# A change to a kernel

A Trainium2 kernel in raw Bass. Each change is traced through the code before it is run; then its result is given, and at the end why.

## The inputs

From the reference program:

~~~python
kernel_name = 'mk_recurrent_d1_jaxref_r8_e7a584'
_drawn_inputs = setup_inputs
def setup_inputs(seed: int=0):
    np.random.seed(seed)
    _w = jnp.asarray
    def _L0_attn_setup():
        import jax, jax.numpy as jnp
        import numpy as np
        DIM = 512
        N_HEADS = 32
        HEAD_DIM = DIM // N_HEADS
        key = jax.random.key(seed)
        k0, k1, k2, k3, k4 = jax.random.split(key, 5)
        B, T = (2, 256)
        x = jax.random.normal(k0, (B, T, DIM), dtype=jnp.float32)
        s = 1.0 / np.sqrt(DIM)
        wq = jax.random.normal(k1, (DIM, DIM), dtype=jnp.float32) * s
        wk = jax.random.normal(k2, (DIM, HEAD_DIM), dtype=jnp.float32) * s
        wv = jax.random.normal(k3, (DIM, HEAD_DIM), dtype=jnp.float32) * s
        wo = jax.random.normal(k4, (DIM, DIM), dtype=jnp.float32) * s
        return {'x': x, 'wq': wq, 'wk': wk, 'wv': wv, 'wo': wo}
    _L0_attn_in = _L0_attn_setup()
    def _L0_ffn_setup():
        import jax, jax.numpy as jnp
        import numpy as np
        THRESHOLD = 3.0
        def _ste_quant_rows(a):
            scale = jnp.max(jnp.abs(a), axis=-1, keepdims=True) / 127.0
            scale = jnp.maximum(scale, 1e-08)
            q = jnp.clip(jnp.round(a / scale), -127.0, 127.0) * scale
            return a + jax.lax.stop_gradient(q - a)
        def _linear8bit(x, W, b):
            col_max = jnp.max(jnp.abs(x), axis=tuple(range(x.ndim - 1)))
            outlier = col_max > THRESHOLD
            x_in = jnp.where(outlier, 0.0, x)
            x_out = jnp.where(outlier, x, 0.0)
            y = _ste_quant_rows(x_in) @ _ste_quant_rows(W).T
            y = y + x_out @ W.T + b
            return y
        key = jax.random.key(seed)
        k1, k2, k3, k4, k5 = jax.random.split(key, 5)
        dim1, dim2 = (512, 2048)
        x = jax.random.normal(k1, (4, 256, dim1), dtype=jnp.float32)
        W1 = jax.random.normal(k2, (dim2, dim1), dtype=jnp.float32) * 0.02
        b1 = jax.random.normal(k3, (dim2,), dtype=jnp.float32) * 0.01
        W2 = jax.random.normal(k4, (dim1, dim2), dtype=jnp.float32) * 0.02
        b2 = jax.random.normal(k5, (dim1,), dtype=jnp.float32) * 0.01
        return {'x': x, 'W1': W1, 'b1': b1, 'W2': W2, 'b2': b2}
    _L0_ffn_in = _L0_ffn_setup()
    _d = {'L0_attn_x': _L0_attn_in['x'], 'L0_attn_wq': _L0_attn_in['wq'], 'L0_attn_wk': _L0_attn_in['wk'], 'L0_attn_wv': _L0_attn_in['wv'], 'L0_attn_wo': _L0_attn_in['wo'], 'L0_ffn_W1': _L0_ffn_in['W1'], 'L0_ffn_b1': _L0_ffn_in['b1'], 'L0_ffn_W2': _L0_ffn_in['W2'], 'L0_ffn_b2': _L0_ffn_in['b2']}
    _x0 = _d['L0_attn_x']
    _d['L0_attn_x'] = jax.random.normal(jax.random.fold_in(jax.random.key(seed), 1), (4, 512, 512), dtype=_x0.dtype)
    del _x0
    return _d
def setup_inputs(seed=0):
    import zlib
    import numpy as np
    out = dict(_drawn_inputs(seed))
    spreads = {}
    factors = {'L0_ffn_b1': 64.0, 'L0_ffn_b2': 62.185}
    for name, (base, spread) in spreads.items():
        noise = np.random.default_rng([zlib.crc32(name.encode()), seed]).standard_normal(out[name].shape)
        drawn = base * np.exp(spread * noise) if base else spread * noise
        out[name] = jnp.asarray(drawn.astype(out[name].dtype))
    for name, factor in factors.items():
        out[name] = (out[name] * factor).astype(out[name].dtype)
    return out
~~~

## The kernel

This version passes the check below. Parts that the changes do not touch are left out, as marked.

~~~python
from contextlib import ExitStack
import concourse.bass as bass
from concourse import mybir
ALU = mybir.AluOpType
ACT = mybir.ActivationFunctionType
AX_X = mybir.AxisListType.X
F32 = mybir.dt.float32
F32R = mybir.dt.float32r
BF16 = mybir.dt.bfloat16
P = 128
BANK = 512
LN_EPS = 1e-5
# ... lines 13 to 15 left out
MAGIC = 12582912.0
SPARE, RUN, STEP = 100, 5, 2.0 ** 25
def block_layernorm_attention_ffn(nc, x, wq, wk, wv, wo, W1, b1, W2, b2, out):
    B, T, D = x.shape
    HD = wk.shape[1]
    H = D // HD
    F = W1.shape[0]
    N = B * T
    KT = D // P
    NT = N // P
    QT = T // P
    FT = F // P
    HPF = P // HD
    U = B * KT
    NPAIR = HPF // 2
# ... lines 31 to 39 left out
    w1q_d = nc.dram_tensor("w1_rounded_scratch", (2, P, D), F32, kind="Internal").ap()
    w2p_d = nc.dram_tensor("w2_parts_scratch", (FT, 2, P, D), F32, kind="Internal").ap()
    with ExitStack() as whole:
        def sem(name):
            return whole.enter_context(nc.semaphore(name))
        def sb_in(ctx):
            return lambda name, shape, dt=F32: ctx.enter_context(nc.sbuf_tensor(name, shape, dt))
        sb = sb_in(whole)
        ps = whole.enter_context(nc.psum_tensor("ps", [P, 8, BANK], F32))
        ident = sb("ident", [P, P])
        magic_row = sb("magic_row", [P, D])
        inlier_row = sb("inlier_row", [P, D])
        b1_col = sb("b1_col", [P, FT])
        big_h = sb("big_h", [P, KT, N], F32R)
        big_l = sb("big_l", [P, KT, N], F32R)
# ... lines 55 to 57 left out
        ob = sb("projected_rows", [P, 2, D])
        w1t_0 = sb("w1t_first", [P, D])
# ... lines 60 to 63 left out
        sa = sb_in(attn_ctx)
        woh = sa("woh", [P, KT, D], F32R)
        wol = sa("wol", [P, KT, D], F32R)
        km = sa("km", [P, B, 2, T], F32R)
        ks = sa("ks", [P, B, 2, T], F32R)
        vones = sa("vones", [P, B, QT, 2 * HD])
        stack = [sa("stack0", [P, NPAIR, T], F32R)]
        later_q = sa("later_q", [P, P])
        def fill_spare(i):
            spare = slice(6 * HD, P)
# ... lines 74 to 94 stand in the diff
        sd = sp_("sd", [P, NT])
        rstd = sp_("rstd", [P, NT])
        nt_ = sp_("newton", [P, NT])
        shift = sp_("shift", [P, NT])
# ... lines 99 to 109 stand in the diff
        s_wload = {n: sem(f"{n}_loaded") for n in ("wo", "wkv", "b1")}
        s_wq = sem("wq_loaded")
        s_wkvz = sem("wkv_zeroed")
        s_pool = sem("pool_step")
        s_const = sem("constants_ready")
        s_dve = sem("dve_step")
# ... lines 116 to 120 left out
        s_pa = sem("a_bank_full")
        s_pah = sem("a_bank_high_taken")
        s_paf = sem("a_bank_free")
        s_tl = sem("rows_low_ready")
        s_wh = sem("weights_high_ready")
        s_wl = sem("weights_low_ready")
        s_qkv = sem("qkv_issued")
        s_magc = sem("column_magic_ready")
        s_z = sem("spare_rows_filled")
        s_kz = sem("later_keys_marked")
        s_ks = sem("score_keys_ready")
        s_sq = [[sem(f"stack{i}_queries{hp}") for hp in range(NPAIR)] for i in range(3)]
        def stack_queries(sp, u):
            b, f = divmod(u, KT)
            tok = slice(T * b, T * (b + 1))
            for hp in range(NPAIR):
                src = slice(2 * HD * hp, 2 * HD * (hp + 1))
                for n, part in enumerate((big_h, big_l, big_h)):
# ... lines 139 to 155 stand in the diff
            return rows[:, :, :].rearrange("p k (o n) -> p k o n", o=1).broadcast_to([P, KT, 6, HD])
        def tiles_of(part):
            if part < 2:
                return slice(QT // 2 * part, QT // 2 * (part + 1))
# ... lines 160 to 165 stand in the diff
                def load_rows(g):
                    if g == 0:
# ... lines 168 to 180 left out
                for g in range(B):
# ... lines 182 to 184 left out
                    if g + 2 <= B:
                        sp.wait_ge(s_xns, 16 * (g + 1))
                        sp.wait_ge(s_pa, a_at[("t", g, KT - 1)] + 1)
                        if g + 2 < B:
                            load_rows(g + 2)
                        else:
                            sp.dma_start(wo_in, wo.rearrange("(k p) n -> p k n", p=P)).then_inc(s_wload["wo"], 16)
                    if g == 1:
                        sp.wait_ge(s_paf, a_at[("q", 0, 0)] + 1)
                        stack_queries(sp, 0)
# ... lines 195 to 205 stand in the diff
                nc.gpsimd.affine_select(out=ident[:, :], in_=ident[:, :], compare_op=ALU.is_equal, fill=0.0,
                                        base=0, pattern=[[-1, P]], channel_multiplier=1).then_inc(s_const, 1)
                scale = float(HD) ** -0.5
# ... lines 209 to 216 stand in the diff
                    step(nc.gpsimd.affine_select(out=band[:, :], in_=band[:, :], compare_op=ALU.is_ge,
                                                 fill=0.0, base=-lo, pattern=[[0, 1]], channel_multiplier=1))
                    step(nc.gpsimd.affine_select(out=band[:, :], in_=band[:, :], compare_op=ALU.is_ge,
# ... lines 220 to 222 left out
                nc.gpsimd.memset(vones[:, :, :, :], 1.0).then_inc(s_const, 1)
                nc.gpsimd.memset(ones_b[:, :], 1.0)
                pool.wait_ge(s_const, 1)
                nc.gpsimd.tensor_copy(ident_b[:, :], ident[:, :]).then_inc(s_const, 1)
                def steps_along(tile, values):
# ... lines 228 to 232 left out
                    step(nc.gpsimd.affine_select(out=tile[:, :], in_=tile[:, :], compare_op=ALU.is_ge, fill=0.0,
                                                 base=-SPARE, pattern=[[0, P]], channel_multiplier=1))
                steps_along(later_q, [STEP ** -s for s in range(RUN)] + [0.0])
# ... lines 236 to 254 stand in the diff
                def deviation(part):
                    act.wait_ge(s_ve, part + 1)
                    r = tiles_of(part)
                    nc.scalar.activation(sd[:, r], ve[:, r], ACT.Sqrt).then_inc(s_sd, 1)
                def normalize(g):
                    act.wait_ge(s_sh, g + 1)
                    for i in range(QT * g, QT * (g + 1) if g else QT // 2):
                        rows = xa[:, i % (2 * QT), :]
                        nc.scalar.activation(rows, rows, ACT.Identity, bias=shift[:, i:i + 1],
                                             scale=rstd[:, i:i + 1]).then_inc(s_xn, 1)
# ... lines 265 to 277 left out
                for kind, g, k in a_order:
                    if kind == "t":
# ... lines 280 to 282 left out
                        if g == 0 and k == KT - 1:
                            for w in range(KT // 2, KT):
                                nc.scalar.copy(wqh[:, w, :], wq_in[w]).then_inc(s_wh, 1)
                        if k == KT - 1 and g + 1 < B:
                            deviation(g + 2)
                    if kind == "kv":
                        n = a_at[("kv", g, 0)]
# ... lines 290 to 305 stand in the diff
                def step(ins):
                    steps[0] += 1
                    ins.then_inc(s_dve, 1)
                    dve.wait_ge(s_dve, steps[0])
                def layernorm(part):
# ... lines 311 to 328 left out
                    if part != 1:
                        nc.vector.scalar_tensor_tensor(out=shift[:, r], in0=mv[:, r, 0], scalar=-1.0, in1=rstd[:, r],
                                                       op0=ALU.mult, op1=ALU.mult).then_inc(s_sh, 1)
                    else:
                        dve.wait_ge(s_xn, QT // 2)
                        for i in range(QT // 2, QT):
                            nc.vector.tensor_scalar(xa[:, i, :], xa[:, i, :], mv[:, i, 0:1], rstd[:, i:i + 1],
                                                    ALU.subtract, ALU.mult).then_inc(s_xn, 1)
# ... lines 337 to 346 stand in the diff
                weight_low(wkvl[:, :, 7 * HD:P], wv_in[:, :, :], wkvh[:, :, 7 * HD:P], 2)
                for k in range(KT // 2):
                    weight_low(wql[:, k, :], wq_in[k], wqh[:, k, :], 3 + k)
                for kind, g, k in a_order:
                    n = a_at[(kind, g, k)]
                    if kind == "t":
                        dve.wait_ge(s_pah, high_at[("t", g, k)] + 1)
                        if g >= 2:
                            dve.wait_ge(s_qkv, g - 1)
                        nc.vector.tensor_tensor(xtl[g % 2][:, k, :], ps[:, n % 8, :],
                                                xth[g % 2][:, k, :].bitcast(F32), ALU.subtract).then_inc(s_tl, 1)
                        if g == 0 and k == KT - 1:
                            for w in range(KT // 2, KT):
                                weight_low(wql[:, w, :], wq_in[w], wqh[:, w, :], 3 + w)
# ... lines 361 to 387 stand in the diff
                                              ).then_inc(s_paf, 1)
                    if kind == "b1":
                        dve.wait_ge(s_pa, n + 1)
                        nc.vector.tensor_copy(b1_col[:, :], ps[:, n % 8, 0:FT]).then_inc(s_paf, 1)
                        dve.wait_ge(s_const, ALL_READY)
                        step(nc.vector.tensor_reduce(colm[:, :], colmax[:, :, :], AX_X, ALU.max))
                        step(nc.vector.tensor_scalar(magc[:, :], colm[:, :], THRESHOLD, MAGIC, ALU.is_le,
                                                     ALU.mult))
                        for c in range(KT):
# ... lines 397 to 408 stand in the diff
                def bank(use):
                    n = a_at[use]
                    if n >= 8:
# ... lines 412 to 425 stand in the diff
                    dst = bank((kind, g, k))
                    if kind == "t":
                        if g == 0:
                            if k:
                                continue
                            for j in range(QT):
                                pe.wait_ge(s_xn, j + 1)
                                for f in range(KT):
                                    last = nc.tensor.transpose(ps[:, f, P * j:P * (j + 1)], xa[:, j, P * f:P * (f + 1)],
                                                               ident[:, :])
                                    if j == QT - 1:
                                        last.then_inc(s_pa, 1)
# ... lines 438 to 443 left out
                        last.then_inc(s_pa, 1)
                    if kind == "kv":
                        if g == 0:
                            pe.wait_ge(s_wkvz, 2)
                            pe.wait_ge(s_wl, 2)
                        three(dst, lambda k: wkvh[:, k, :], lambda k: wkvl[:, k, :],
                              lambda k: xh[:, k, :], lambda k: xl[:, k, :],
                              ready=KT * g + 1).then_inc(s_pa, 1)
                    if kind == "q":
                        c = slice(P * k, P * (k + 1))
                        three(dst, lambda k: wqh[:, k, c], lambda k: wql[:, k, c],
# ... lines 455 to 461 stand in the diff
                            if j == QT - 2:
                                last.then_inc(s_qkv, 1)
                        last.then_inc(s_pa, 1)
# ... lines 465 to 480 stand in the diff
        ta = sa("ta", [P, T // 32, 32])
        tb = sa("tb", [P, T // 32, 32])
        rec = sa("rec", [P, 2, T // 32])
# ... lines 484 to 489 left out
        tail_rows = sa("tail_rows", [P, 2, D])
        w1_rec = sa("w1_rec", [P, 2])
        xs = sa("xs", [P, 3])
        MAXB, STB, PVB, MISCB = (0, 1, 2), (3, 4, 5), 6, 7
# ... lines 494 to 496 left out
        PIECES = [[(0, True, 0, 2)], [(1, False, 0, 2), (1, True, 0, 2)], [(2, False, 0, 2)],
                  [(2, True, 0, 2), (3, True, 0, 2)], [(3, False, 0, 1)], [(3, False, 1, 1)]]
        BANKS = [(0, 0, 1), (0, 1, 1), (0, 2, 1), (0, 3, 1), (1, 0, 1), (1, 1, 1), (1, 2, 1), (1, 3, 1),
                 (2, 0, 2), (2, 2, 2), (3, 0, 4)]
        NB = len(BANKS)
# ... lines 502 to 548 left out
        STEPS = CH * (U + 3) + LAG
        PV_AT = {11: (0, 0), 16: (0, 1), 22: (1, 0), 27: (1, 1)}
# ... lines 551 to 556 stand in the diff
        EVENLY = (3, 7, 12, 16)
        PROJECT_AT = spread_over([(j, EVENLY) for j in range(QT)])
# ... lines 559 to 569 left out
        def projected(g, after=0):
# ... lines 571 to 586 left out
        def tail_tile(g, after=0):
# ... lines 588 to 607 left out
        def ring_free(engine, use):
            if use:
                kind, i = use
# ... lines 611 to 623 left out
        with nc.Block() as block:
# ... lines 625 to 630 left out
            def quantize_x(dve, i, part):
                if part == 0:
# ... lines 633 to 635 left out
                    nc.vector.tensor_reduce(xs[:, 0:1], xm[:, :], AX_X, ALU.max,
                                            apply_absolute_value=True).then_inc(s_xst, 1)
# ... lines 638 to 644 left out
                if part == 3:
                    dve.wait_ge(s_xst, 3 * i + 3)
                    nc.vector.scalar_tensor_tensor(out=xm[:, :], in0=xi[:, :], scalar=xs[:, 0:1],
                                                   in1=magic_row[:, :], op0=ALU.mult,
                                                   op1=ALU.add).then_inc(s_xt, 1)
            @block.sync
            def _(sp):
# ... lines 652 to 657 stand in the diff
                        sp.wait_ge(s_z, u + 1)
                    sp.wait_ge(s_mh, u + 1)
# ... lines 660 to 706 left out
            def _(pool):
# ... lines 708 to 715 stand in the diff
                            pool.wait_ge(s_xes, 16 * u)
                        nc.gpsimd.tensor_tensor(xm[:, :], xi[:, :], inlier_row[:, :],
                                                ALU.mult).then_inc(s_xm, 1)
                    u = unit_at(g, XROUND_AT)
                    if u >= 0:
                        pool.wait_ge(s_xt, u + 1)
                        nc.gpsimd.tensor_tensor(xm[:, :], xm[:, :], magic_row[:, :],
                                                ALU.subtract).then_inc(s_xr, 1)
                    if unit_at(g, W1_ROUND_AT) == U - 1:
                        pool.wait_ge(s_w1m, 1)
                        nc.gpsimd.tensor_tensor(w1t_0[:, :], w1t_0[:, :], magic_row[:, :],
                                                ALU.subtract).then_inc(s_w1r, 1)
# ... lines 728 to 735 left out
                    if u >= 0:
                        pool.wait_ge(s_ah, u + 1)
                        nc.gpsimd.tensor_tensor(attended(big_l, u), tb[:, :, :].rearrange("p a b -> p (a b)"),
                                                attended(big_h, u).bitcast(F32), ALU.subtract).then_inc(s_al, 1)
                    u, s_ = scored(g)
                    p, i = divmod(s_, NB)
                    if u >= 0 and s_ < 2 * NB and i + 1 in KT_END:
                        kt = KT_END.index(i + 1)
                        pool.wait_ge(s_exp, 2 * NB * u + NB * p + KT_END[kt])
# ... lines 745 to 747 left out
                        nc.gpsimd.affine_select(out=d, in_=d, compare_op=ALU.is_ge, fill=0.0, base=0,
                                                pattern=[[0, NPAIR], [1, P]],
# ... lines 750 to 762 stand in the diff
                        o = P_OFF[kt] + h0 * w
                        nc.scalar.activation(probs[p][:, o:o + nh * w], ps[:, STB[n % NST], 0:nh * w],
# ... lines 765 to 771 left out
                    if u >= 0:
                        act.wait_ge(s_xr, u + 1)
                        nc.scalar.mul(xm[:, :], xm[:, :], xs[:, 1:2]).then_inc(s_xe, 1)
# ... lines 775 to 792 left out
            def _(dve):
                steps = [0]
                def step(ins, wait=True):
                    steps[0] += 1
                    ins.then_inc(s_d2, 1)
                    if wait:
                        dve.wait_ge(s_d2, steps[0])
# ... lines 800 to 820 left out
                for g in range(STEPS):
                    if g < CH * U:
# ... lines 823 to 831 left out
                        else:
                            qt, _, p0, npar = PIECES[m][0]
# ... lines 834 to 854 left out
                    if unit_at(g, W1_SCALE_AT) == U - 1:
                        dve.wait_ge(s_w1n[0], 16)
                        nc.vector.tensor_reduce(w1_rec[:, 0:1], xi[:, :], AX_X, ALU.max,
                                                apply_absolute_value=True).then_inc(s_w1st, 1)
# ... lines 859 to 867 left out
                    if unit_at(g, W2_SCALE_AT) == U - 1:
                        dve.wait_ge(s_w2p, 16)
                        nc.vector.tensor_reduce(cst[:, 2:3], probs[0][:, 0:F], AX_X, ALU.max,
                                                apply_absolute_value=True).then_inc(s_w2st, 1)
# ... lines 872 to 876 left out
                    if unit_at(g, W1_LOW_AT) == U - 1:
                        dve.wait_ge(s_w1hi, 1)
                        dve.wait_ge(s_sm[(U - 1) % 3], 16 * ((U - 1) // 3 + 1))
                        nc.vector.tensor_tensor(flat[1], ps[:, STB[0], :], flat[0].bitcast(F32),
                                                ALU.subtract).then_inc(s_w1lo, 1)
                    if maximized(g, 0) >= 0:
# ... lines 883 to 887 left out
                        nc.vector.tensor_copy(high.bitcast(F32R), whole).then_inc(s_rh, 1)
                        dve.wait_ge(s_rh, u + 1)
# ... lines 890 to 898 stand in the diff
                        pe.wait_ge(s_sq[u % 3][hp], 16 * 3 * (u // 3 + 1))
                    bank, before = ring_at["p", n]
                    ring_free(pe, before)
                    bank, o = ps[:, bank, :], 0
                    for qt, own, p0, npar in PIECES[m]:
                        rows = slice(0, P if own else 6 * HD)
# ... lines 905 to 914 left out
                def scores(u, s):
                    p, i = divmod(s, NB)
                    kt, h0, nh = BANKS[i]
                    w = T - P * kt
# ... lines 919 to 924 stand in the diff
                                           ks[:, u // KT, p, P * kt:P * (kt + 1)],
# ... lines 926 to 931 stand in the diff
                        pe.wait_ge(s_msk, masked_count(u, p, kt))
                        w = T - P * kt
                        for j in range(NPAIR):
                            o = P_OFF[kt] + j * w
                            ins = nc.tensor.matmul(ps[32 * j:32 * j + 32, PVB, P * kt:T],
                                                   vones[:, u // KT, kt, :], probs[p][:, o:o + w],
                                                   start=(kt == 0), stop=(kt == QT - 1))
                    ins.then_inc(s_pv, 1)
                def misc_bank(use):
                    before = [o for o in misc[:misc_at[use]] if bank_of(o) == bank_of(use)]
                    if before:
                        kind, i, j = before[-1]
# ... lines 944 to 964 left out
                def maxima(u):
# ... lines 966 to 972 left out
                    for qt in range(QT):
                        last = nc.tensor.transpose(dst[0:2 * HPF, P * qt:P * (qt + 1)],
                                                   row_hl[:, u % 2, qt, :, :].rearrange("p n h -> p (n h)"),
                                                   ident[:, :])
                    last.then_inc(s_mt, 1)
# ... lines 978 to 983 stand in the diff
                    for at, (p, group) in PV_AT.items():
                        if unit_at(g, at) >= 0:
# ... lines 986 to 1052 left out
        HB, SQ = 4, 32
# ... lines 1054 to 1134 left out
        with nc.Block() as block:
# ... lines 1136 to 1143 left out
            def _(sp):
# ... lines 1145 to 1159 left out
                def load_w1_turned(f):
                    sp.wait_ge(s_w1k[f % 2], X_LOADED + 16 * (f // 2))
                    for b in range(HB):
                        rows = w1q_d[f % 2, :, :].rearrange("(a i) (b n) -> b i a n", a=HB, b=HB)[b]
# ... lines 1164 to 1758 left out
~~~

## The check

Each version is built for the chip and then run in the instruction-level simulator with its race detector on. The run must end, and the outputs must be finite and agree with the reference within bounds. A version can fail by a data race, a semaphore race, a deadlock, NaN or inf, wrong values, a read of memory that it has not written, or a refusal by the build. The simulator fills memory that was never written with NaN and refuses most reads of bytes that still belong to an earlier tile.

## Change 1, to the kernel above

~~~diff
--- before.py
+++ after.py
@@ -74,21 +74,27 @@
             return nc.gpsimd.tensor_copy(stack[i][spare, :, :].rearrange("r h (j k) -> r (h j) k", k=P),
                                          later_q[spare, :].rearrange("r (o k) -> r o k", o=1)
                                          .broadcast_to([P - 6 * HD, NPAIR * QT, P]))
+        cols = sa("cols", [P, 4])
+        later_k = sa("later_k", [P, P])
+        ones_b = sa("ones_b", [P, P], BF16)
+        until_scored = ExitStack()
+        su = sb_in(until_scored)
+        wqh = su("wqh", [P, KT, D], F32R)
+        wql = su("wql", [P, KT, D], F32R)
+        xth = [su(f"xth{i}", [P, KT, BANK], F32R) for i in range(2)]
+        xtl_1 = su("xtl1", [P, KT, BANK], F32R)
         prep = ExitStack()
         sp_ = sb_in(prep)
+        xtl = [sp_("xtl0", [P, KT, BANK], F32R), xtl_1]
         ident_b = sp_("ident_b", [P, P], BF16)
-        ones_b = sp_("ones_b", [P, P], BF16)
         xa = sp_("xa", [P, 2 * QT, D])
         wk_in = sp_("wk_in", [P, KT, HD])
         wv_in = sp_("wv_in", [P, KT, HD])
-        wqh = sp_("wqh", [P, KT, D], F32R)
-        wql = sp_("wql", [P, KT, D], F32R)
         wkvh, wkvl = w1h_0, w1l_0
-        xth = [sp_(f"xth{i}", [P, KT, BANK], F32R) for i in range(2)]
-        xtl = [sp_(f"xtl{i}", [P, KT, BANK], F32R) for i in range(2)]
         wq_in = [ob[:, 0, :], ob[:, 1, :], w1t_0[:, :], magic_row[:, :]]
         wo_in = xa[:, 0:KT, :]
-        kvf, kvh, kvl = ob[:, 0, :], ob[:, 1, :], w1t_0[:, :]
+        kvf, kvh = ob[:, 0, :], ob[:, 1, :]
+        diag = w1t_0[:, 0:KT * P // 2].bitcast(BF16).rearrange("p (c k) -> p c k", k=P)
         bnst = sp_("bnst", [P, NT, 6])
         mv = sp_("mv", [P, NT, 2])
         ve = sp_("ve", [P, NT])
@@ -99,11 +105,8 @@
         colmax = sp_("colmax", [P, KT, B])
         colm = sp_("colm", [P, KT])
         magc = sp_("magc", [P, KT])
-        diag = sp_("diag", [P, KT, P], BF16)
-        cols = sp_("cols", [P, 6])
         band = sp_("band", [P, 1])
         b1_in = sp_("b1_in", [FT, P])
-        later_k = sp_("later_k", [P, P])
         s_x0 = [sem(f"x_tile{j}_loaded_then_later_stage") for j in range(QT)]
         X_LOADED = 16
         s_x = [None] + [sem(f"x_loaded{g}") for g in range(1, B)]
@@ -139,17 +142,21 @@
                     sp.dma_start(stack[u % 3][2 * HD * n:2 * HD * (n + 1), hp, :].bitcast(F32),
                                  part[src, f, tok].bitcast(F32)).then_inc(s_sq[u % 3][hp], 16)
         a_order = [("t", 0, k) for k in range(KT)]
-        for g in range(B):
-            a_order += [("kv", g, 0), ("q", g, 0)]
-            if g + 1 < B:
-                a_order += [("q", g, k) for k in range(1, 3)]
-                a_order += [("t", g + 1, k) for k in range(KT)]
-                a_order += [("q", g, k) for k in range(3, KT)] + [("v", g, 0)]
+        for g in range(B - 1):
+            at = 3 if g + 2 < B else 2
+            a_order += [("kv", g, 0)] + [("q", g, k) for k in range(at)]
+            a_order += [("t", g + 1, k) for k in range(KT)]
+            if g + 2 < B:
+                a_order += [("q", g, 3), ("v", g, 0)]
             else:
-                a_order += [("q", g, k) for k in range(1, KT - 2)] + [("v", g, 0), ("b1", 0, 0)]
-                a_order += [("q", g, KT - 2), ("magic", 0, 0), ("q", g, KT - 1)]
-        a_at = {use: n for n, use in enumerate(a_order)}
-        high_at = {use: n for n, use in enumerate(u for u in a_order if u[0] in ("t", "kv", "q"))}
+                a_order += [("q", g, 2), ("v", g, 0), ("b1", 0, 0), ("q", g, 3)]
+        LAST = B - 1
+        late = [("magic", 0, 0), ("kv", LAST, 0), ("q", LAST, 0), ("q", LAST, 1), ("v", LAST, 0),
+                ("q", LAST, 2), ("q", LAST, 3)]
+        a_at = {use: n for n, use in enumerate(a_order + late)}
+        high_at = {use: n for n, use in enumerate([u for u in a_order if u[0] in ("t", "kv", "q")] + late)}
+        def late_low_count(k):
+            return len(a_order) + k + 1
         def keys_of(weights):
             return weights[:, :, 0:6 * HD].rearrange("p k (c n) -> p k c n", n=HD)
         def repeated(rows):
@@ -160,6 +167,31 @@
             return slice(QT * (part - 1), QT * part)
         def rows_of(g):
             return slice(QT * (g % 2), QT * (g % 2 + 1))
+        pool_steps = [0]
+        def score_keys(pool, g):
+            low = slice(4 * HD, 6 * HD)
+            pool.wait_ge(s_pah, high_at[("kv", g, 0)] + 1)
+            pool_steps[0] += 1
+            nc.gpsimd.tensor_tensor(kvh[low, :], kvf[low, :], kvh[low, :], ALU.subtract).then_inc(s_pool, 1)
+            pool.wait_ge(s_pool, pool_steps[0])
+            for p in range(2):
+                pool_steps[0] += 1
+                nc.gpsimd.tensor_tensor(km[:, g, p, :], kvh, cols[:, p:p + 1].broadcast_to([P, T]),
+                                        ALU.mult).then_inc(s_pool, 1)
+            pool.wait_ge(s_pool, pool_steps[0])
+            for p in range(2):
+                nc.gpsimd.tensor_tensor(ks[:, g, p, :], km[:, g, p, :].bitcast(F32),
+                                        cols[:, 2 + p:3 + p].broadcast_to([P, T]), ALU.add).then_inc(s_ks, 1)
+            pool.wait_ge(s_ks, 2 * (g + 1))
+            for p in range(2):
+                nc.gpsimd.tensor_copy(km[6 * HD:P, g, p, :].rearrange("r (j k) -> r j k", k=P),
+                                      later_k[6 * HD:P, :].rearrange("r (o k) -> r o k", o=1)
+                                      .broadcast_to([P - 6 * HD, QT, P])).then_inc(s_kz, 1)
+            pool.wait_ge(s_kz, 2 * (g + 1))
+        def product(pe, dst, n, lh, ll, rh, rl):
+            k, part = divmod(n, 3)
+            left, right = ((lh, rh), (lh, rl), (ll, rh))[part]
+            return nc.tensor.matmul(dst, left(k), right(k), start=(n == 0), stop=(n == 3 * KT - 1))
         with nc.Block() as block:
             @block.sync
             def _(sp):
@@ -195,11 +227,10 @@
                 sp.wait_ge(s_xns, 16 * B)
             @block.gpsimd
             def _(pool):
-                steps = [0]
                 def step(ins):
-                    steps[0] += 1
+                    pool_steps[0] += 1
                     ins.then_inc(s_pool, 1)
-                    pool.wait_ge(s_pool, steps[0])
+                    pool.wait_ge(s_pool, pool_steps[0])
                 nc.gpsimd.memset(wkvh[:, :, 6 * HD:7 * HD].bitcast(F32), 0.0).then_inc(s_wkvz, 1)
                 nc.gpsimd.memset(wkvl[:, :, 6 * HD:7 * HD].bitcast(F32), 0.0).then_inc(s_wkvz, 1)
                 step(nc.gpsimd.memset(ident[:, :], 1.0))
@@ -209,8 +240,8 @@
                 bands = []
                 for p in range(2):
                     bands += [(p, HD * p, HD, scale), (p, 2 * HD + HD * p, HD, scale),
-                              (2 + p, 4 * HD + HD * p, HD, scale),
-                              (4 + p, 6 * HD + p, 1, -1.0), (4 + p, 6 * HD + 2 + p, 1, -1.0)]
+                              (p, 4 * HD + HD * p, HD, scale),
+                              (2 + p, 6 * HD + p, 1, -1.0), (2 + p, 6 * HD + 2 + p, 1, -1.0)]
                 step(nc.gpsimd.memset(cols[:, :], 0.0))
                 for n, lo, size, v in bands:
                     step(nc.gpsimd.memset(band[:, :], v))
@@ -236,19 +267,13 @@
                 steps_along(later_k, [-STEP ** t for t in range(RUN + 1)])
                 fill_spare(0).then_inc(s_z, 1)
                 pool.wait_ge(s_z, 1)
-                for g in range(B):
-                    pool.wait_ge(s_paf, a_at[("kv", g, 0)] + 1)
-                    if g:
-                        pool.wait_ge(s_kz, 2 * g)
-                    for p in range(2):
-                        nc.gpsimd.tensor_tensor(ks[:, g, p, :], km[:, g, p, :].bitcast(F32),
-                                                cols[:, 4 + p:5 + p].broadcast_to([P, T]), ALU.add).then_inc(s_ks, 1)
-                    pool.wait_ge(s_ks, 2 * (g + 1))
-                    for p in range(2):
-                        nc.gpsimd.tensor_copy(km[6 * HD:P, g, p, :].rearrange("r (j k) -> r j k", k=P),
-                                              later_k[6 * HD:P, :].rearrange("r (o k) -> r o k", o=1)
-                                              .broadcast_to([P - 6 * HD, QT, P])).then_inc(s_kz, 1)
-                pool.wait_ge(s_kz, 2 * B)
+                for g in range(B - 1):
+                    score_keys(pool, g)
+                for k in range(KT):
+                    pool.wait_ge(s_wh, 2 + KT + k + 1)
+                    nc.gpsimd.tensor_tensor(wol[:, k, :], wo_in[:, k, :], woh[:, k, :].bitcast(F32),
+                                            ALU.subtract).then_inc(s_wl, 1)
+                pool.wait_ge(s_wl, 2 + KT + KT)
             IDENT_READY, COLS_READY, ALL_READY = 1, 2, 3
             @block.scalar
             def _(act):
@@ -290,16 +315,18 @@
                         act.wait_ge(s_pa, n + 1)
                         act.wait_ge(s_wl, 2 + KT)
                         if g:
-                            act.wait_ge(s_paf, a_at[("v", g - 1, 0)] + 1)
+                            act.wait_ge(s_pa, a_at[("v", g - 1, 0)] + 1)
+                            act.wait_ge(s_ks, 2 * g)
                         nc.scalar.copy(kvf, ps[:, n % 8, :])
                         nc.scalar.copy(kvh.bitcast(F32R), ps[:, n % 8, :]).then_inc(s_pah, 1)
                         if g + 1 < B:
                             normalize(g + 1)
                     if kind == "q":
                         high(("q", g, k), big_h[:, k, T * g:T * (g + 1)])
-                    if kind == "b1":
+                    if (kind, g, k) in (("t", LAST, KT - 1), ("q", LAST - 1, 2)):
                         act.wait_ge(s_wload["wo"], 16)
-                        nc.scalar.copy(woh[:, :, :], wo_in).then_inc(s_wh, 1)
+                        for w in ((0, 1) if kind == "t" else (2, 3)):
+                            nc.scalar.copy(woh[:, w, :], wo_in[:, w, :]).then_inc(s_wh, 1)
             @block.vector
             def _(dve):
                 steps = [0]
@@ -337,10 +364,10 @@
                 def weight_low(dst, src, hi, n):
                     dve.wait_ge(s_wh, n)
                     nc.vector.tensor_tensor(dst, src, hi.bitcast(F32), ALU.subtract).then_inc(s_wl, 1)
-                def low(use, dst, hi):
+                def low(use, dst, hi, freed):
                     n = a_at[use]
                     dve.wait_ge(s_pah, high_at[use] + 1)
-                    nc.vector.tensor_tensor(dst, ps[:, n % 8, :], hi.bitcast(F32), ALU.subtract).then_inc(s_paf, 1)
+                    nc.vector.tensor_tensor(dst, ps[:, n % 8, :], hi.bitcast(F32), ALU.subtract).then_inc(s_paf, freed)
                 layernorm(0)
                 layernorm(1)
                 weight_low(keys_of(wkvl), repeated(wk_in), keys_of(wkvh), 1)
@@ -361,27 +388,16 @@
                         if k == KT - 1:
                             if g + 1 < B:
                                 layernorm(g + 2)
-                            for j in range(KT):
-                                nc.vector.tensor_reduce(colmax[:, j, g:g + 1], ps[:, a_at[("t", g, j)] % 8, :], AX_X,
-                                                        ALU.max, apply_absolute_value=True).then_inc(s_paf, 1)
-                    if kind == "kv":
+                            for j in range(0, KT, 2):
+                                first = a_at[("t", g, j)] % 8
+                                nc.vector.tensor_reduce(colmax[:, j:j + 2, g], ps[:, first:first + 2, :], AX_X,
+                                                        ALU.max, apply_absolute_value=True).then_inc(s_paf, 2)
+                    if kind == "q":
+                        low(("q", g, k), big_l[:, k, T * g:T * (g + 1)], big_h[:, k, T * g:T * (g + 1)],
+                            2 if k == 0 else 1)
+                    if kind == "v":
                         if g == 0:
                             dve.wait_ge(s_const, COLS_READY)
-                        dve.wait_ge(s_pah, high_at[("kv", g, 0)] + 1)
-                        if g:
-                            dve.wait_ge(s_pa, a_at[("v", g - 1, 0)] + 1)
-                        step(nc.vector.tensor_tensor(kvl, kvf, kvh, ALU.subtract))
-                        for p in range(2):
-                            step(nc.vector.tensor_scalar(km[:, g, p, :], kvh, cols[:, p:p + 1], None,
-                                                         ALU.mult))
-                            ins = nc.vector.scalar_tensor_tensor(out=km[:, g, p, :], in0=kvl,
-                                                                 scalar=cols[:, 2 + p:3 + p],
-                                                                 in1=km[:, g, p, :].bitcast(F32),
-                                                                 op0=ALU.mult, op1=ALU.add)
-                        ins.then_inc(s_paf, 1)
-                    if kind == "q":
-                        low(("q", g, k), big_l[:, k, T * g:T * (g + 1)], big_h[:, k, T * g:T * (g + 1)])
-                    if kind == "v":
                         dve.wait_ge(s_pa, n + 1)
                         nc.vector.tensor_copy(vones[:, g, :, 0:HD],
                                               ps[:, n % 8, :].rearrange("p (j c) -> p j c", c=P)[:, :, P - HD:P]
@@ -397,12 +413,6 @@
                             last = nc.vector.tensor_scalar(diag[:, c, :], ident_b[:, :], magc[:, c:c + 1], None,
                                                            ALU.mult)
                         last.then_inc(s_magc, 1)
-                        weight_low(wol[:, :, :], wo_in, woh[:, :, :], 3 + KT)
-                    if kind == "magic":
-                        dve.wait_ge(s_pa, n + 1)
-                        nc.vector.tensor_copy(magic_row[:, :], ps[:, n % 8, :]).then_inc(s_paf, 1)
-                        dve.wait_ge(s_paf, n + 1)
-                        step(nc.vector.tensor_scalar(inlier_row[:, :], magic_row[:, :], 0.0, None, ALU.is_gt))
             @block.tensor
             def _(pe):
                 pe.wait_ge(s_const, IDENT_READY)
@@ -412,14 +422,12 @@
                         pe.wait_ge(s_paf, n - 7)
                     return ps[:, n % 8, :]
                 def three(dst, lh, ll, rh, rl, ready=None, weights=None):
-                    for k in range(KT):
-                        if ready is not None:
-                            pe.wait_ge(s_tl, ready + k)
-                        if weights is not None:
-                            pe.wait_ge(s_wl, weights + k)
-                        nc.tensor.matmul(dst, lh(k), rh(k), start=(k == 0), stop=False)
-                        nc.tensor.matmul(dst, lh(k), rl(k), start=False, stop=False)
-                        last = nc.tensor.matmul(dst, ll(k), rh(k), start=False, stop=(k == KT - 1))
+                    for n in range(3 * KT):
+                        if n % 3 == 0 and ready is not None:
+                            pe.wait_ge(s_tl, ready + n // 3)
+                        if n % 3 == 0 and weights is not None:
+                            pe.wait_ge(s_wl, weights + n // 3)
+                        last = product(pe, dst, n, lh, ll, rh, rl)
                     return last
                 for kind, g, k in a_order:
                     xh, xl = xth[g % 2], xtl[g % 2]
@@ -455,7 +463,7 @@
                               lambda k: xh[:, k, :], lambda k: xl[:, k, :],
                               weights=2 + 1 if g == 0 and k == 0 else None).then_inc(s_pa, 1)
                     if kind == "v":
-                        pe.wait_ge(s_paf, a_at[("kv", g, 0)] + 1)
+                        pe.wait_ge(s_pah, high_at[("kv", g, 0)] + 1)
                         for j in range(QT):
                             last = nc.tensor.transpose(dst[:, P * j:P * (j + 1)], kvf[:, P * j:P * (j + 1)],
                                                        ident[:, :])
@@ -465,16 +473,11 @@
                     if kind == "b1":
                         pe.wait_ge(s_wload["b1"], 16)
                         nc.tensor.transpose(dst[:, 0:FT], b1_in[:, :], ident[0:FT, 0:FT]).then_inc(s_pa, 1)
-                    if kind == "magic":
-                        pe.wait_ge(s_magc, 1)
-                        for c in range(KT):
-                            last = nc.tensor.matmul(dst[:, P * c:P * (c + 1)], ones_b[:, :], diag[:, c, :],
-                                                    start=True, stop=True)
-                        last.then_inc(s_pa, 1)
         prep.close()
-        stack += [sa(f"stack{i}", [P, NPAIR, T], F32R) for i in (1, 2)]
+        until_scored.close()
         NP_ = NPAIR * sum(T - P * k for k in range(QT))
         probs = [sa(f"probs{p}", [P, NP_]) for p in range(2)]
+        stack += [sa(f"stack{i}", [P, NPAIR, T], F32R) for i in (1, 2)]
         P_OFF = [NPAIR * sum(T - P * j for j in range(k)) for k in range(QT)]
         rowmax = sa("rowmax", [P, 2, QT + 2, HPF])
         row_hl = sa("row_hl", [P, 2, QT, 2, HPF])
@@ -551,6 +554,13 @@
         NORM_AT = {19: 0, 27: 1, 30: 2, 33: 3}
         SHARE_AT, HIGH_AT, LOW_AT = 30, 34, 33
         XLOAD_AT, XMASK_AT, XSCALE_AT, XROUND_AT, XBACK_AT, XSTORE_AT = -1, 15, 21, 25, 26, 30
+        LATE_AT = {("kv", LAST, 0): 0, ("q", LAST, 0): 6, ("q", LAST, 1): 12, ("v", LAST, 0): 18,
+                   ("q", LAST, 2): 18, ("q", LAST, 3): 24}
+        LATE_STEPS = 3 * KT // 2
+        LATE_BANK = {("magic", 0, 0): STB[2], ("kv", LAST, 0): PVB, ("q", LAST, 0): STB[2], ("q", LAST, 1): STB[1],
+                     ("v", LAST, 0): PVB, ("q", LAST, 2): STB[0], ("q", LAST, 3): PVB}
+        def late_row(k):
+            return tail_rows[:, k % 2, :]
         T0 = 2 * CH + 4 - LAG
         def spread_over(windows):
             return {T0 + CH * w + at: (j, k) for j, (w, steps) in enumerate(windows) for k, at in enumerate(steps)}
@@ -652,6 +662,8 @@
                 def queries(u):
                     if u >= 3:
                         sp.wait_ge(s_st, 2 * NB * (u - 2))
+                    if u >= KT * LAST:
+                        sp.wait_ge(s_paf, late_low_count(KT - 1))
                     stack_queries(sp, u)
                 def maxima(u):
                     if u < 3:
@@ -708,8 +720,16 @@
                 for i in (1, 2):
                     fill_spare(i).then_inc(s_z, 1)
                     pool.wait_ge(s_z, i + 1)
+                score_keys(pool, LAST)
+                for k in range(KT):
+                    pool.wait_ge(s_pah, high_at[("q", LAST, k)] + 1)
+                    rows = slice(T * LAST, T * (LAST + 1))
+                    nc.gpsimd.tensor_tensor(big_l[:, k, rows], late_row(k), big_h[:, k, rows].bitcast(F32),
+                                            ALU.subtract).then_inc(s_paf, 1)
                 for g in range(STEPS):
                     u = unit_at(g, XMASK_AT)
+                    if u == 0:
+                        pool.wait_ge(s_pah, high_at[("magic", 0, 0)] + 1)
                     if u >= 0:
                         pool.wait_ge(s_xl, 16 * (u + 1))
                         if u:
@@ -750,13 +770,39 @@
                                                 channel_multiplier=-1).then_inc(s_msk, 1)
             @block.scalar
             def _(act):
+                def late_evicted(use):
+                    kind, _, k = use
+                    act.wait_ge(s_pa, a_at[use] + 1)
+                    full = ps[:, LATE_BANK[use], :]
+                    if kind == "magic":
+                        nc.scalar.copy(magic_row[:, :], full)
+                        nc.scalar.mul(inlier_row[:, :], full, 1.0 / MAGIC).then_inc(s_pah, 1)
+                    if kind == "kv":
+                        nc.scalar.copy(kvf, full)
+                        nc.scalar.copy(kvh.bitcast(F32R), full).then_inc(s_pah, 1)
+                    if kind == "q":
+                        if k >= 2:
+                            act.wait_ge(s_paf, late_low_count(k - 2))
+                        nc.scalar.copy(late_row(k), full)
+                        nc.scalar.copy(big_h[:, k, T * LAST:T * (LAST + 1)], full).then_inc(s_pah, 1)
+                    if kind == "v":
+                        nc.scalar.copy(vones[:, LAST, :, 0:HD],
+                                       full.rearrange("p (j c) -> p j c", c=P)[:, :, P - HD:P]).then_inc(s_pah, 1)
                 for g in range(STEPS):
+                    if g == 1:
+                        late_evicted(("magic", 0, 0))
+                    for use, at in LATE_AT.items():
+                        if g == at + (1 if use[0] == "v" else LATE_STEPS):
+                            late_evicted(use)
                     u, s_ = scored(g)
                     if 0 <= u < U and s_ < 2 * NB:
                         n = 2 * NB * u + s_
                         p, i = divmod(s_, NB)
                         kt, h0, nh = BANKS[i]
                         w = T - P * kt
+                        if n == NB:
+                            act.wait_ge(s_kz, 2 * B)
+                            act.wait_ge(s_paf, late_low_count(KT - 1))
                         act.wait_ge(s_st, n + 1)
                         if u:
                             act.wait_ge(s_pv, pv_count(u - 1, p, group_of(kt)))
@@ -890,9 +936,43 @@
                         nc.vector.tensor_tensor(row_hl[:, u % 2, :, 1, :], whole, high, ALU.subtract).then_inc(s_rl, 1)
             @block.tensor
             def _(pe):
+                def late_products(g):
+                    if g == 0:
+                        pe.wait_ge(s_magc, 1)
+                        for c in range(KT):
+                            last = nc.tensor.matmul(ps[:, LATE_BANK["magic", 0, 0], P * c:P * (c + 1)], ones_b[:, :],
+                                                    diag[:, c, :], start=True, stop=True)
+                        last.then_inc(s_pa, 1)
+                    for use, at in LATE_AT.items():
+                        kind, _, k = use
+                        dst = ps[:, LATE_BANK[use], :]
+                        if kind == "v" and g == at:
+                            pe.wait_ge(s_pah, high_at[("kv", LAST, 0)] + 1)
+                            for j in range(QT):
+                                last = nc.tensor.transpose(dst[:, P * j:P * (j + 1)], kvf[:, P * j:P * (j + 1)],
+                                                           ident[:, :])
+                            last.then_inc(s_pa, 1)
+                        if kind in ("kv", "q") and at <= g < at + LATE_STEPS:
+                            if use == ("q", LAST, 0) and g == at:
+                                pe.wait_ge(s_pah, high_at[("magic", 0, 0)] + 1)
+                            if use == ("q", LAST, 3) and g == at:
+                                pe.wait_ge(s_pah, high_at[("v", LAST, 0)] + 1)
+                            c = slice(P * k, P * (k + 1))
+                            for n in range(2 * (g - at), 2 * (g - at) + 2):
+                                if kind == "kv":
+                                    last = product(pe, dst, n, lambda k: wkvh[:, k, :], lambda k: wkvl[:, k, :],
+                                                   lambda k: xth[LAST % 2][:, k, :], lambda k: xtl[LAST % 2][:, k, :])
+                                else:
+                                    last = product(pe, dst, n, lambda k: wqh[:, k, c], lambda k: wql[:, k, c],
+                                                   lambda k: xth[LAST % 2][:, k, :], lambda k: xtl[LAST % 2][:, k, :])
+                            if g == at + LATE_STEPS - 1:
+                                last.then_inc(s_pa, 1)
                 def max_piece(u, c):
                     hp, m = divmod(c, 6)
                     n = CH * u + c
+                    if c == 0 and u == KT * LAST:
+                        pe.wait_ge(s_ks, 2 * B)
+                        pe.wait_ge(s_kz, 2 * B)
                     if c == 0 and u < 3:
                         pe.wait_ge(s_z, u + 1)
                     if m == 0:
@@ -919,6 +999,8 @@
                     n = 2 * NB * u + s
                     if s == 0:
                         pe.wait_ge(s_sm[u % 3], 16 * (u // 3 + 1))
+                    if n == 0:
+                        pe.wait_ge(s_pah, high_at[("q", LAST, 2)] + 1)
                     if n >= NST:
                         pe.wait_ge(s_exp, n - NST + 1)
                     ins = nc.tensor.matmul(ps[:, STB[n % NST], 0:nh * w].rearrange("p (h q) -> p h q", h=nh),
@@ -926,6 +1008,8 @@
                                            stack[u % 3][:, h0:h0 + nh, P * kt:T], start=True, stop=True)
                     ins.then_inc(s_st, 1)
                 def pv(u, p, group):
+                    if group == 0 and 2 * u + p == 0:
+                        pe.wait_ge(s_pah, high_at[("q", LAST, 3)] + 1)
                     if group == 0 and 2 * u + p:
                         pe.wait_ge(s_pvf, 2 * u + p)
                     for kt in GROUPS[group]:
@@ -978,6 +1062,7 @@
                 for g in range(STEPS):
                     if g < CH * U:
                         max_piece(*divmod(g, CH))
+                    late_products(g)
                     u, s_ = scored(g)
                     if 0 <= u < U and s_ < 2 * NB:
                         scores(u, s_)
~~~

### Trace

1. The hunks, in order.
- Allocation: `cols` (now [P, 4]), `later_k` and `ones_b` move to `sa`. A new stack `until_scored` holds `wqh`, `wql`, `xth`, `xtl_1`. `xtl0` stays in `prep`. `kvl` goes and `diag` becomes a bf16 view of `w1t_0`.
- The `a_order` loop stops at batch B-2. A `late` list takes kv, q and v of batch LAST and "magic". `a_at` and `high_at` are renumbered, and `late_low_count` is new.
- New `score_keys` on Pool (`kvh`, `kvf`, `km`, `ks`; s_pah, s_pool, s_ks, s_kz) and new `product`.
- Pool: bands renumbered, and `wol` is now made on Pool (s_wh, s_wl).
- Act: new kv waits, and `woh` is copied in four pieces.
- DVE: `low` takes `freed`, colmax reduces two banks at once, the kv and magic blocks go.
- PE: "v" waits on s_pah, and magic goes.
- `until_scored.close()` follows `prep.close()`. `probs` is allocated before `stack1/2`.
- Second block: `LATE_AT`, `LATE_BANK`, `late_row`, with late work on SP, Pool, Act and PE.

2. Numbers: B=4, T=512, D=512, HD=16, KT=QT=4, NPAIR=4, U=16, NB=11, LAST=3. From PIECES and `divmod(c, 6)`, CH=24.
`a_order`: t0 0-3; kv0 4; q0 5-7; t1 8-11; q03 12; v0 13; kv1 14; q1 15-17; t2 18-21; q13 22; v1 23; kv2 24; q20 25; q21 26; t3 27-30; q22 31; v2 32; b1 33; q23 34. The length is 35.
Late indices: magic 35, kv3 36, q30 37, q31 38, v3 39, q32 40, q33 41.

3. Is `ps[:, first:first + 2, :]` inside the 8 banks? `first` is `a_at % 8` for j=0 and j=2.
- t0: 0, 2.
- t1: 8%8=0, 10%8=2.
- t2: 18%8=2, 20%8=4.
- t3: 27%8=3, 29%8=5.

The largest slice is 5:7, so none wraps. Each slice covers the banks of j and j+1.

4. Does s_paf still count uses in order? DVE increments: t0 gives 2+2=4. q00 gives 2, which also stands for kv0, reaching 6. Then 7, 8; t1 12; q03 13; v0 14. The total at the end of block 1 is 35, which matches `len(a_order)`.
Bank 4 (kv0) is reused at n=12 with `pe.wait_ge(s_paf, 5)`. That value is first passed on the jump from 4 to 6. The incrementing op waited for s_pah of q00, which Act raises after the kv0 copies. The bank is free by then.

5. Who wrote the late PE operands, and who owns those bytes when they are read? `late_products` runs in the second block and reads `wqh[:, k, c]`, `wql[:, k, c]`, `xth[LAST % 2]` = `xth1` and `xtl[LAST % 2]` = `xtl_1`. All four are allocated through `su`, and `until_scored.close()` stands before that block. Their space is released and the next allocations are `probs0`, `probs1`, then `stack1`, `stack2`.

Sizes per partition:
- `wqh`, `wql`, `xth0`, `xth1`, `xtl1`: 4×512×4 = 8192 B each, 40960 B in total.
- NP_ = 4×(512+384+256+128) = 5120 floats = 20480 B, so two `probs` tiles take 40960 B.

The totals are equal. If the freed range is refilled in order, `probs0` lies over `wqh`, `wql` and half of `xth0`. `probs1` lies over the rest of `xth0`, `xth1` and `xtl1`. `stack1` then starts on the old `prep` range. So the reads go through the old names to bytes those same names wrote in block 1, which is the data wanted. What remains is the order against the first `probs` writes. The allocator's placement is not printed.

6. Are the `probs` writes ordered after the late reads? One guard in Act is `if n == NB: act.wait_ge(s_kz, 2 * B)` with `act.wait_ge(s_paf, late_low_count(KT - 1))`. It covers p=1, the first write to `probs1`.
The first write to `probs0` (n=0) covers `wqh`. It waits on `s_st >= 1`, the first score matmul, which waits on `s_pah >= high_at[q32] + 1`.
q33 reads `wqh` and `wql` at steps 24-29. The Trainium skill's page "PSUM — Partial Sum Buffer" states that matmuls start and complete in program order. So those reads finish before score 0 if score 0 is issued at step 29 or later.
`scored` and LAG are left out. `STEPS = CH * (U + 3) + LAG` and `T0 = 2 * CH + 4 - LAG` put scoring a unit or more behind the maxima. The printed lines do not fix the step.

7. Do the late banks collide? Bank 5 holds magic (step 0), then q30 (step 6), guarded by `s_pah` of magic. Bank 6 holds kv3 (0-5), v3 (18) after s_pah of kv3, and q33 (24) after s_pah of v3. pv(0,0,0) waits for s_pah of q33. Banks 4 and 3 hold q31 and q32. Score n=0 waits for s_pah of q32, which Act raises after the q30 and q31 copies.
s_pa order on PE is magic, kv, q30, q31, v3 (18), q32 (23), q33 (29), matching 35-41. Act evicts at steps 1, 6, 12, 18, 19, 24, 30, matching `high_at`.
The interleaved `max_piece` matmuls use MAXB 0-2 and MISCB 7, none of the late banks, so no open group loses its bits.

8. `score_keys`: is the arithmetic kept? Rows 64:96 of `kvh` become `kvf - kvh`. The old kvl band with columns 2+p now sits in column p of `cols`, on those same rows. So `km` is unchanged, and the -1 bands move from 4+p to 2+p, as read. The start partition 64 is common to all three operands.
The next kv copy waits on `s_ks >= 2g`, so Pool has finished with `kvh`. It also waits on s_pa of v(g-1), so PE has finished with `kvf`.
In block 2 `kvf`/`kvh` are `ob`, which projection reuses from T0. Those waits are left out.

9. `diag` lies over `w1t_0`, which is also `wq_in[2]`. Its readers are Act's `wqh` copy and DVE's `weight_low`, the latter having waited on s_wh. DVE writes `diag` at b1, long after, with `step` waits in between. The shape is 256 floats → 512 bf16 → [P, 4, 128]. The PE read waits on s_magc.

10. `woh` and `wol`: s_wh runs 2+4=6, then 7..10, and Pool waits for 7+k. s_wl goes from 6 to 10, with the DVE increments finished long before.
`wo_in` is `xa[:, 0:4]`, loaded at g=2 after the t2 transposes. Act first waits for it after t3's last piece, with no cycle back to SP.

11. Late low parts: `late_row(k)` alternates two rows of `tail_rows`. k≥2 waits for `late_low_count(k-2)` = 36 or 37, Pool's subtraction on that row. Pool first runs `score_keys(LAST)`, which needs only kv3's eviction, so no cycle forms.
`inlier_row` = full × (1/MAGIC) may be one rounding off 1.0, a relative error near 1e-7 before quantisation. It could flip a few roundings but is small. SP's queries for u≥12 wait for s_paf 39.

12. Weighing. No bank index, counter or wait cycle fails on the printed lines. The riskiest new accesses are the PE reads of `wqh`, `wql`, `xth1`, `xtl1` after `until_scored.close()`. The bytes were written under those names. `probs1` is closed by the `n == NB` waits. `probs0` is closed through `act.wait_ge(s_st, n + 1)` provided scoring starts at step 29 or later, which depends on lines left out. A stale-owner refusal or a race there stays possible but is not shown. The forecast is a pass.

Verdict before the run: it passes the check (chance of passing: 62 in 100).

### Result

The version failed with a data race.

~~~text
RaceCondition: Single-core race (core 0)
READ(colmax) without proper synchronization with prior op WRITE(colmax) which is DVE instruction #109, but this READ is only synchronized with DVE instructions through #103.
Prior Instruction I-608 : DVE TensorReduce out=[dt.float32@colmax_set+3:[[16, 128], [4, 2]]] in=[dt.float32@ps_set+1536:[[4096, 128], [512, 2], [1, 512]]] op=AluOpType.max axis=AxisListType.X apply_absolute_value=True  update:S[a_bank_free]+=2
Current Instruction I-617 : DVE TensorReduce wait:S[constants_ready]>=3 out=[dt.float32@colm_set:[[4, 128], [1, 4]]] in=[dt.float32@colmax_set:[[16, 128], [4, 4], [1, 4]]] op=AluOpType.max axis=AxisListType.X  update:S[dve_step]++1
~~~

## Trying a fix

I-617 reduces `colmax` into `colm`. The message says that I-608, DVE #109, wrote `colmax` at offset 3 (batch 3, first bank 3), while I-617 knows only DVE work through #103. Program order alone does not make a same-engine result visible. Formerly kv3's `step` waits came between `colmax` and `colm`; the change deletes that DVE block, and no own-completion wait follows the two `colmax` reductions of t3. The `b1` copy raises `s_paf` to n+1 = 34, which needs every earlier DVE increment, so a wait there covers both reductions. DVE's last `low` also raises `s_paf` to 35 unwaited, and Pool now adds to that count in the next block; as a precaution a wait for `len(a_order)` is added.

~~~diff
--- before.py
+++ after.py
@@ -407,4 +407,5 @@
                         nc.vector.tensor_copy(b1_col[:, :], ps[:, n % 8, 0:FT]).then_inc(s_paf, 1)
                         dve.wait_ge(s_const, ALL_READY)
+                        dve.wait_ge(s_paf, n + 1)
                         step(nc.vector.tensor_reduce(colm[:, :], colmax[:, :, :], AX_X, ALU.max))
                         step(nc.vector.tensor_scalar(magc[:, :], colm[:, :], THRESHOLD, MAGIC, ALU.is_le,
@@ -414,4 +415,5 @@
                                                            ALU.mult)
                         last.then_inc(s_magc, 1)
+                dve.wait_ge(s_paf, len(a_order))
             @block.tensor
             def _(pe):
~~~

At `b1`, 31 counts up to t3, one for q22, one for v2 and one for the copy make exactly 34, so the wait cannot pass before both reductions land. The final total is 35. Both waits follow DVE's own increments, whose inputs do not depend on them, so no cycle forms. The remaining risk is a second fault in the later block: the late operands in released space or the first `probs` writes, whose step rests on left-out lines. Chance of passing: 70 in 100.

The patched version passed the check.

The run confirms that the patched version is free of the reported race in the simulator; it was not run on a chip. The wait for 34 at `b1` cures the fault, though 31 would cover both reductions too if the Vector engine's increments land in program order; the wait for 34 also holds for q22, v2 and the `b1` copy. The wait for `len(a_order)` was not tested alone, so the run does not show that it is needed. The earlier kernel too ended this loop on an unwaited `low`, and passed, but no printed line of its second block adds to `s_paf`. No part of the change is given up.

## Why change 1 failed

The message shows that this same-engine read of an earlier result needs a wait or an explicit drain. Before the change the "kv" block's `step(nc.vector.tensor_tensor(kvl, kvf, kvh, ALU.subtract))` and its wait on `s_dve` stood in between. A second path ran through the PE: its "v" of batch 3 waited for `s_paf` at kv3's count, and the Vector engine's "v" copy, ahead of b1, waited for the `s_pa` that followed. The change moves kv3 and v3 behind b1, so both paths are gone. The Trainium skill's page "VectorE: DVE Perf Modes" agrees on program order, but reports that one intervening Vector op removed the stale read. At least three intervene here, so harm on a chip is unclear.

The trace in hindsight. Step 1 recorded "the kv and magic blocks go" for the Vector engine, but did not list the `step(...)` waits that left with them. Step 3 checked `ps[:, first:first + 2, :]` only as a bank range, and step 4 counted `s_paf` only for the PE's bank reuse. The read of `colmax[:, :, :]` at b1 was not visited, although step 2's order puts it after t3, q22 and v2.

Step 9 leans on `step` waits before `diag`; at b1 the first of them belongs to the racing read itself and comes after it. Step 11's counts 36 and 37 for `late_low_count(k-2)` stand. Step 12 ranked the reads after `until_scored.close()` as riskiest; the patched version keeps them unchanged and passes, in the simulator only. Its forecast of a pass failed on a pair of Vector instructions that no step had weighed.

To carry over. When a change removes or moves a block from an engine's stream, list the waits that go with it, self-waits included. Then check each later read of that engine's own earlier writes for an explicit drain in between or a wait that reaches the write: on the writer's semaphore, on that of a later compute instruction of the same engine, or through another engine that waited for one of these.
